# A change to a kernel

A Trainium2 kernel in raw Bass. Each change is traced through the code before it is run; then its result is given, and at the end why.

## The kernel

This version passes the check below. Parts that the changes do not touch are left out, as marked.

~~~python
from contextlib import ExitStack
import numpy as np
import concourse.bass as bass
from concourse import mybir
F32 = mybir.dt.float32
F32R = mybir.dt.float32r
BF16 = mybir.dt.bfloat16
I16 = mybir.dt.int16
I32 = mybir.dt.int32
U32 = mybir.dt.uint32
ALU = mybir.AluOpType
ACT = mybir.ActivationFunctionType
AX = mybir.AxisListType.X
N, D = 3125, 256
RT, NT = 100, 32
GT, NG = 4, 8
GC = RT * GT
NP = RT * NT
LASTROWS = N - RT * (NT - 1)
KD = D // 128
EC, NCH = 125, 400
UC = 4
NU = NCH // UC
ITC = 2 * UC
NIT = NU // 2
UE = UC * EC
# ... lines 27 to 36 stand in the diff
EXACT = 256
STEPS = 6
EPS = 1e-5
HEADS0, DH0 = 8, 32
HEADS1, DH1 = 8, 64
INNER = HEADS1 * DH1
E0, E1, HID1 = 6, 8, 682
HCH = [(k * 128, min(128, HID1 - k * 128)) for k in range((HID1 + 127) // 128)]
TOP = 2
NBLK = (NP * TOP + E1 * 127) // 128
NBLK += NBLK % 2
MUL = 64
NEG = -1e30
START = 16
def wait_alone(eng, sem, value, passed):
    eng.wait_ge(sem, START + value)
    eng.sem_inc(passed, 1)
def build(nc, A, out, debug=None):
    top = ExitStack()
    names = [0]
    held = []
    def sems(*wanted):
        got = [nc.alloc_semaphore(name=n) for n in wanted]
        engines = (nc.gpsimd, nc.sync, nc.scalar, nc.vector, nc.tensor)
        for n, (sem, name) in enumerate(zip(got, wanted)):
            if "gathered" not in name:
                engines[n % len(engines)].sem_inc(sem, START)
        nc.all_engine_barrier()
        held.extend(got)
        return got
    def phase(f, *args):
        f(nc, *args)
        if held:
            nc.clear_and_free_semaphores(held)
            held.clear()
            nc.all_engine_barrier()
    def sb(ctx, name, shape, dt=F32):
        names[0] += 1
        return ctx.enter_context(nc.sbuf_tensor(f"{name}_{names[0]}", shape, dt))
    with top:
        x_rows = sb(top, "x_rows", [RT, NT, D])
        ident = sb(top, "ident", [128, 128])
        iota_w = sb(top, "iota_w", [EC, W])
        src_t = sb(top, "src_t", [EC, NCH], I32)
        rel0 = sb(top, "rel0", [EC, NCH])
        base_row = sb(top, "base_row", [1, NU], I32)
        rounds_t = sb(top, "rounds_t", [1, 1], I32)
        eps_t = sb(top, "eps_t", [128, 1])
        crowded_t = sb(top, "crowded_t", [1, 1], I32)
        bank = [top.enter_context(nc.psum_tensor(f"bank{k}", [128, 512], F32)) for k in range(8)]
        h_dram = nc.dram_tensor("h_dram", (NP, D), F32).ap()
# ... lines 88 to 95 stand in the diff
              base_dram, span_dram, ea8_dram)
        tables = (src_t, rel0, base_row, rounds_t, iota_w)
        with ExitStack() as ctx:
            nf = sb(ctx, "nf", [128, KD, NP])
            phase(norm_transpose, "n0", sems, sb, x_rows, ident, eps_t, bank, nf, False)
            with ExitStack() as ctx_mix:
# ... lines 102 to 108 stand in the diff
        if debug == "l0a":
            return store_rows(nc, sems, x_rows, out)
        with ExitStack() as ctx:
            xt = sb(ctx, "xt", [128, KD, NP])
            phase(norm_transpose, "n1", sems, sb, x_rows, ident, eps_t, bank, xt, False)
            phase(expert_mlp, A, sems, sb, bank, xt, x_rows)
        if debug == "l0":
            return store_rows(nc, sems, x_rows, out)
        with ExitStack() as ctx:
            xt = sb(ctx, "xt", [128, KD, NP])
            wcomb = sb(ctx, "wcomb", [128, KD, D])
            phase(norm_transpose, "n2", sems, sb, x_rows, ident, eps_t, bank, xt, True)
            phase(galerkin_and_nodes, A, sems, sb, bank, xt, wcomb, h_dram)
            phase(edge_convolution, A, sems, sb, bank, tables, ident, xt, wcomb, x_rows, h_dram, ea8_dram)
        if debug == "l1a":
            return store_rows(nc, sems, x_rows, out)
        with ExitStack() as ctx:
# ... lines 126 to 129 left out
            slot_i = sb(ctx, "slot_i", [RT, NT, TOP], I32)
            expert_i = sb(ctx, "expert_i", [1, NBLK], I32)
            with ExitStack() as ctx_w:
# ... lines 133 to 135 left out
                with ExitStack() as ctx_xt:
                    xt = sb(ctx_xt, "xt", [128, KD, NP])
                    phase(norm_transpose, "n3", sems, sb, x_rows, ident, eps_t, bank, xt, False, (mean_var, rstd),
                          lambda sp: load_experts(sp, A, w13, w2, w_in))
                    phase(route, "r1", A, sems, sb, bank, xt, False, E1, ("rw1",), (), None, picked, weight)
                phase(dispatch, sems, sb, bank, x_rows, mean_var, rstd, picked, slot_i, expert_i, x_slots)
                phase(expert_swiglu, sems, sb, bank, ident, expert_i, x_slots, y_slots, w13, w2, w_in)
            phase(combine, sems, sb, x_rows, slot_i, weight, y_slots)
        store_rows(nc, sems, x_rows, out)
def store_rows(nc, sems, x_rows, out):
    stored, = sems("out_stored")
    with nc.Block() as block:
        @block.sync
        def _(sp):
            sp.dma_start(out[0:RT * (NT - 1), :].rearrange("(t p) d -> p t d", p=RT),
                         x_rows[:, 0:NT - 1, :]).then_inc(stored, 16)
            sp.dma_start(out[RT * (NT - 1):N, :], x_rows[0:LASTROWS, NT - 1, :]).then_inc(stored, 16)
            sp.wait_ge(stored, START + 32)
def setup(nc, A, sems, sb, x_rows, ident, iota_w, src_t, rel0, base_row, rounds_t, eps_t,
          base_dram, span_dram, ea8_dram):
    (x_in, edges_in, ident_zero, ident_done, iota_done, conv, mm_done, mm_stored, bc_loaded,
# ... lines 157 to 160 left out
    with ExitStack() as ctx:
        dst_t = sb(ctx, "dst_t", [EC, NCH], I32)
        dst_f = sb(ctx, "dst_f", [EC, NCH])
        dst_c = sb(ctx, "dst_c", [NU, UE], I32)
        dst_cf = sb(ctx, "dst_cf", [NU, UE])
        lo = sb(ctx, "lo", [NU, 1])
        hi = sb(ctx, "hi", [NU, 1])
# ... lines 168 to 174 left out
        iota_i = sb(ctx, "iota_i", [EC, W], I32)
        ea = sb(ctx, "ea", [128, NCH * EC // EP])
        ea_parts = [sb(ctx, f"ea_part{m}", [128, NCH * EC // EP], F32R) for m in range(PARTS)]
        with nc.Block() as block:
            @block.scalar
            def _(act):
                act.dma_start(ea[:, :], A["ea8"].rearrange("a (p n) -> (a p) n", p=EP)).then_inc(ea_in, 16)
                act.wait_ge(ea_in, START + 16)
                nc.scalar.activation(ea_parts[0][:, :], ea[:, :], ACT.Copy).then_inc(ea_high, 1)
                for at, part, ready in ((0, 0, ea_high), (16, 0, ea_high), (8, 1, ea_low)):
                    act.wait_ge(ready, START + 1)
                    act.dma_start(ea8_dram[at:at + 8, :].rearrange("a (p n) -> (a p) n", p=EP), ea_parts[part][:, :].bitcast(F32))\
                       .then_inc(ea_stored, 16)
                act.wait_ge(ea_stored, START + 48)
            @block.sync
            def _(sp):
                sp.dma_start(dst_t[:, :], A["dst_t"]).then_inc(edges_in, 16)
                sp.dma_start(dst_c[:, :], A["dst_c"]).then_inc(edges_in, 16)
                sp.dma_start(src_t[:, :], A["src_t"]).then_inc(edges_in, 16)
                sp.dma_start(x_rows[:, :, :], A["x_rows"]).then_inc(x_in, 16)
                sp.wait_ge(mm_done, START + 1)
                sp.dma_start(base_dram.rearrange("(p j) -> p j", j=1), lo[:, :]).then_inc(mm_stored, 16)
# ... lines 197 to 203 left out
            def _(pool):
                nc.gpsimd.memset(ident[:, :], 0.0).then_inc(ident_zero, 1)
                nc.gpsimd.iota(iota_i[:, :], pattern=[[1, W]], base=0, channel_multiplier=0).then_inc(iota_done, 1)
                nc.gpsimd.iota(starts_i[:, :], pattern=[[W, MAXROUNDS]], base=0, channel_multiplier=0).then_inc(iota_done, 1)
                pool.wait_ge(ident_zero, START + 1)
                nc.gpsimd.affine_select(out=ident[:, :], in_=ident[:, :], compare_op=ALU.not_equal, fill=1.0,
                                        base=0, pattern=[[-1, 128]], channel_multiplier=1).then_inc(ident_done, 1)
            @block.vector
            def _(dve):
                nc.vector.memset(eps_t[:, :], EPS)
                dve.wait_ge(iota_done, START + 2)
                nc.vector.tensor_copy(iota_w[:, :], iota_i[:, :])
                nc.vector.tensor_copy(starts[:, :], starts_i[:, :]).then_inc(conv, 1)
                dve.wait_ge(edges_in, START + 48)
                nc.vector.tensor_copy(dst_f[:, :], dst_t[:, :]).then_inc(conv, 1)
                nc.vector.tensor_copy(dst_cf[:, :], dst_c[:, :]).then_inc(conv, 1)
# ... lines 220 to 238 left out
def norm_transpose(nc, tag, sems, sb, x_rows, ident, eps_t, bank, xt, by_vector, keep=None, prefetch=None):
# ... lines 240 to 251 left out
                def _(sp):
                    prefetch(sp)
# ... lines 254 to 280 left out
            def _(pe):
                with pe.Fori(0, NG) as g:
                    for j in range(GT):
                        pe.wait_ge(normed[j], START + g + 1)
                        pe.wait_ge(copied[j], START + g)
                        for k in range(KD):
                            ins = nc.tensor.transpose(bank[j][:, k * RT:(k + 1) * RT], xn[:, j, k * 128:(k + 1) * 128],
                                                      ident[0:RT, 0:RT])
                        ins.then_inc(turned[j], 1)
            @block.scalar
            def _(act):
                act.wait_ge(aggr_done, START + 1)
                nc.scalar.activation(std[:, :], mv[:, :, 1], ACT.Sqrt, bias=eps_t[0:RT, :], scale=1.0).then_inc(std_done, 1)
                with act.Fori(0, NG) as g:
                    for j in range(GT):
                        act.wait_ge(turned[j], START + g + 1)
                        nc.scalar.activation(xt[:, :, bass.ds(g * GC + j * RT, RT)],
                                             bank[j][:, 0:KD * RT].rearrange("p (k r) -> p k r", k=KD),
                                             ACT.Copy).then_inc(copied[j], 1)
def linear_attention(nc, A, sems, sb, bank, xt, mix):
# ... lines 301 to 304 left out
    NH = 128 // DH0
    with ExitStack() as ctx:
# ... lines 307 to 319 left out
        ones = sb(ctx, "ones", [RT, 128])
        zeros = sb(ctx, "zeros", [1, 512])
# ... lines 322 to 328 left out
        with nc.Block() as block:
            @block.sync
            def _(sp):
                for t, name in ((wkv, "wkv0"), (wq, "wq0"), (wo, "wo0")):
                    sp.dma_start(t[:, :, :], A[name].rearrange("(k p) n -> p k n", p=128)).then_inc(w_in, 16)
                for t, name in ((bk_bc, "L0_mix_bk"), (bv_bc, "L0_mix_bv")):
                    sp.dma_start(t[:, :], A[name].rearrange("(o n) -> o n", o=1).broadcast_to((RT, D))).then_inc(w_in, 16)
                for t, name in ((bq, "L0_mix_bq_t"), (bo, "L0_mix_bo_t")):
                    sp.dma_start(t[:, :], A[name]).then_inc(w_in, 16)
            @block.gpsimd
            def _(pool):
# ... lines 340 to 345 left out
                nc.gpsimd.affine_select(out=row_bias[:, 1:2], in_=row_bias[:, 1:2], compare_op=ALU.is_ge, fill=NEG,
                                        base=LASTROWS - 1, pattern=[[0, 1]], channel_multiplier=-1).then_inc(mask_done, 1)
# ... lines 348 to 351 left out
            def _(pe):
# ... lines 353 to 355 left out
                with pe.Fori(0, NG) as g:
# ... lines 357 to 363 left out
                    for j in range(GT):
# ... lines 365 to 372 left out
                        ins.then_inc(acc_mm, 1)
                nc.tensor.matmul(acc[:, :], zeros[:, 0:128], zeros[:, :], start=False, stop=True,
                                 skip_group_check=True).then_inc(zero_mm, 1)
                pe.wait_ge(bd_done, START + 1)
                with pe.Fori(0, NG) as g:
                    cols = bass.ds(g * GC, GC)
# ... lines 379 to 399 left out
            def _(dve):
                dve.wait_ge(w_in, START + 16 * 7)
                dve.wait_ge(mask_done, START + 6)
                def keys(g, last):
                    for j in range(GT):
                        n = g * GT + j
                        dve.wait_ge(kv_mm, START + n + 1)
                        dve.wait_ge(acc_mm, START + g * GT)
# ... lines 408 to 423 left out
                for f in range(KD):
                    for h in range(NH):
                        s = slice(h * DH0, (h + 1) * DH0)
# ... lines 427 to 429 left out
                with dve.Fori(0, NG) as g:
# ... lines 431 to 440 left out
                    for f in range(KD):
# ... lines 442 to 448 left out
                        ins = nc.vector.tensor_tensor(o_t[:, f, :], bank[2 + f][:, 0:GC], dn[:, f, :], ALU.mult)
                    ins.then_inc(o_done, 1)
            @block.scalar
            def _(act):
# ... lines 453 to 458 left out
                with act.Fori(0, NG) as g:
                    for f in range(KD):
                        n = g * KD + f
                        act.wait_ge(nd_mm, START + g * KD)
                        act.wait_ge(q_mm, START + n + 1)
                        act.wait_ge(qm_done, START + n + 1)
                        nc.scalar.activation(qr[:, f, :], bank[f][:, 0:GC], ACT.Relu, bias=bq[:, f:f + 1], scale=1.0)\
                          .then_inc(qr_done, 1)
                        nc.scalar.activation(qm[:, f, :], qm[:, f, :], ACT.Exp).then_inc(qe_done, 1)
                    for f in range(KD):
                        n = g * KD + f
# ... lines 470 to 665 stand in the diff
         "w_in bias t1_mm t1 h_mm h high low split w_high w_split nf_high nf_low msg_low a_in a chunk_mm msg "
         "r_mm hn_mm xn_mm z_mm r hn_used t n z blend nf passed").split()))
    NH = KT // HB
    AHEAD = 2
    HH = HN // 2
    with ExitStack() as ctx:
        w1 = sb(ctx, "w1", [128, KD, D])
        w2 = sb(ctx, "w2", [128, KD, D])
        wih = [sb(ctx, f"wih{m}", [128, KD, 3 * D], F32R) for m in range(PARTS)]
# ... lines 675 to 684 left out
        parts = sb(ctx, "parts", [128, PARTS, KT, D], F32R)
        stage = sb(ctx, "stage", [128, HB, D], F32R)
        a_cols = sb(ctx, "a_cols", [128, KT, GC], BF16)
# ... lines 688 to 692 left out
        with nc.Block() as block:
            @block.sync
            def _(sp):
                crowded = sp.value_load(crowded_t[0:1, 0:1], min_val=0, max_val=1)
                with sp.If(crowded < 1):
# ... lines 698 to 701 left out
                    sp.dma_start(b2_bc[:, :], A["L0_gnn_b2"].rearrange("(o n) -> o n", o=1).broadcast_to((128, D)))\
                      .then_inc(w_in, 16)
                    with sp.Fori(0, STEPS) as s:
                        with sp.Fori(0, NG) as g:
                            sp.wait_ge(a_done, START + (s * NG + g) * NH)
                            sp.dma_start(a_cols[:, :, :], a_dram[bass.ds(g, 1), :, :, :].rearrange("o p k c -> (o p) k c"))\
                              .then_inc(a_in, 16)
                    sp.wait_ge(a_done, START + STEPS * NG * NH)
                    sp.dma_start(a_cols[:, :, :], a_dram[0, :, :, :]).then_inc(a_in, 16)
            @block.gpsimd
            def _(pool):
                crowded = pool.value_load(crowded_t[0:1, 0:1], min_val=0, max_val=1)
# ... lines 714 to 726 left out
            def _(pe):
                crowded = pe.value_load(crowded_t[0:1, 0:1], min_val=0, max_val=1)
                with pe.If(crowded < 1):
                    pe.wait_ge(w_in, START + 16 * 8)
                    pe.wait_ge(w_split, START + 2)
                    with pe.Fori(0, STEPS) as s:
# ... lines 733 to 752 left out
                        with pe.Fori(0, NG // 2) as i:
                            for b in range(2):
                                n = s * NG + i * 2 + b
                                pe.wait_ge(msg_low, START + n * KD)
                                for c in range(NH):
                                    wide = a_wide[(b * NH + c) % 2]
                                    pe.wait_ge(split, START + s * NH + c + 1)
# ... lines 760 to 791 left out
            def _(dve):
                crowded = dve.value_load(crowded_t[0:1, 0:1], min_val=0, max_val=1)
                with dve.If(crowded < 1):
# ... lines 795 to 807 left out
                    with dve.Fori(0, STEPS) as s:
# ... lines 809 to 819 left out
                        with dve.Fori(0, NG // 2) as i:
                            for b in range(2):
                                g = i * 2 + b
                                cols = bass.ds(g * GC, GC)
# ... lines 824 to 887 left out
def gated_graph_by_edges(nc, A, sems, sb, bank, tables, nf, h_dram, crowded_t):
    src_t, rel0, base_row, rounds_t, iota_w = tables
# ... lines 890 to 896 left out
    with ExitStack() as ctx:
# ... lines 898 to 908 left out
        base = sb(ctx, "base", [1, NU], I32)
        idx = sb(ctx, "idx", [EC, 2, UC], I32)
        rows = [sb(ctx, f"rows{j}", [EC, D]) for j in range(ITC)]
        hot = sb(ctx, "hot", [EC, 2, UC, W])
# ... lines 913 to 930 left out
        with nc.Block() as block:
# ... lines 932 to 974 left out
            def _(pe):
                crowded = pe.value_load(crowded_t[0:1, 0:1], min_val=0, max_val=1)
                with pe.If(crowded > 0):
# ... lines 978 to 981 left out
                    with pe.Fori(0, STEPS) as s:
                        wait_alone(pe, nf_done, s * NG, passed)
                        with pe.Fori(0, NG) as g:
                            q = s * NG + g
                            cols = bass.ds(g * GC, GC)
# ... lines 987 to 1000 left out
                        with pe.Fori(0, rounds) as r:
                            wait_alone(pe, reset, pe.snap(resets, min_val=0, max_val=STEPS * MAXROUNDS), passed)
                            with pe.Fori(0, NIT) as i:
                                its = count(pe, reg)
                                for b in range(2):
                                    pe.wait_ge(hot_ready[b], START + its + i + 1)
                                    pe.wait_ge(added, START + (its + i) * 2)
                                    for j in range(UC):
                                        pe.wait_ge(gathered[b * UC + j], i * 16 + 16)
                                        for k in range(KD):
                                            ins = nc.tensor.matmul(p_sum[b][:, k * W:(k + 1) * W],
                                                                   rows[b * UC + j][:, k * 128:(k + 1) * 128],
                                                                   hot[:, b, j, :], start=(j == 0 and k == 0), stop=(j == UC - 1),
                                                                   skip_group_check=True)
# ... lines 1015 to 1018 left out
                        with pe.Fori(0, NG) as g:
                            cols = bass.ds(g * GC, GC)
# ... lines 1021 to 1037 left out
            def _(dve):
                crowded = dve.value_load(crowded_t[0:1, 0:1], min_val=0, max_val=1)
                with dve.If(crowded > 0):
# ... lines 1041 to 1045 left out
                    with dve.Fori(0, STEPS) as s:
# ... lines 1047 to 1057 left out
                        with dve.Fori(0, rounds) as r:
                            wait_alone(dve, tab, dve.snap(tabs, min_val=0, max_val=1 << 20), passed)
                            with dve.Fori(0, NIT) as i:
# ... lines 1061 to 1068 left out
                                for b in range(2):
                                    at = dve.value_load(base[0:1, bass.ds(i * 2 + b, 1)], min_val=0, max_val=NP)
# ... lines 1071 to 1134 left out
            def _(act):
                with act.Fori(0, NG) as g:
                    for j in range(GT):
                        t = g * GT + j
                        act.wait_ge(turned, START + t - 1)
                        nc.scalar.activation(s_t[:, j % 2, :, :], a_t[:, :, bass.ds(t * RT, RT)], ACT.Copy).then_inc(staged, 1)
# ... lines 1141 to 1151 left out
            def _(dve):
                with dve.Fori(0, NG) as g:
                    for j in range(GT):
                        dve.wait_ge(turned, START + g * GT + j + 1)
                        row = x_rows[:, bass.ds(g * GT + j, 1), :].rearrange("p a d -> p (a d)")
                        nc.vector.tensor_tensor(row, row, bank[j][0:RT, 0:D], ALU.add).then_inc(added, 1)
def route(nc, tag, A, sems, sb, bank, xt, hidden, count, w_names, b_names, gates=None, picked=None, wt=None):
    (w_in, hid_mm, hid_done, lg_mm, lg_done, step, ex_done, staged, top_done, gate_done) = sems(*(f"{tag}_{s}" for s in (
        "w_in hid_mm hid lg_mm lg step exp staged top gate").split()))
# ... lines 1161 to 1171 left out
        at = sb(ctx, "at", [RT, NT, 8], U32)
        at_f = sb(ctx, "at_f", [RT, NT, 8]) if picked is None else picked
        iota_i = sb(ctx, "iota8i", [RT, 8], I32)
# ... lines 1175 to 1179 left out
            def _(sp):
                sp.wait_ge(step, START + 1)
                sp.dma_start(w1[:, :, :], A[w_names[0]].rearrange("(k p) n -> p k n", p=128)).then_inc(w_in, 16)
                if hidden:
                    sp.dma_start(w2[:, :], A[w_names[1]]).then_inc(w_in, 16)
                    sp.dma_start(b1[:, :], A[b_names[0]].rearrange("(p o) -> p o", o=1)).then_inc(w_in, 16)
                    sp.dma_start(b2[:, 0:count], A[b_names[1]].rearrange("(o n) -> o n", o=1).broadcast_to((RT, count)))\
                      .then_inc(w_in, 16)
            @block.gpsimd
            def _(pool):
                nc.gpsimd.iota(iota_i[:, :], pattern=[[1, 8]], base=0, channel_multiplier=0).then_inc(staged, 1)
# ... lines 1191 to 1229 left out
                def then(ins):
                    n[0] += 1
                    ins.then_inc(step, 1)
                    dve.wait_ge(step, START + n[0])
# ... lines 1234 to 1291 left out
        ones = sb(ctx, "ones", [1, RT])
# ... lines 1293 to 1296 left out
            def _(sp):
                for t, name in zip(w, ("L0_ffn_expert_w1", "L0_ffn_expert_w2", "L0_ffn_expert_w3")):
                    for e in range(E0):
                        sp.dma_start(t[:, e, :, :], A[name][e].rearrange("(k p) n -> p k n", p=128)).then_inc(w_in, 16)
                for t, name in ((b1, "L0_ffn_expert_b1_t"), (b2, "L0_ffn_expert_b2_t")):
                    sp.dma_start(t[:, :, :], A[name]).then_inc(w_in, 16)
                sp.dma_start(b3[:, :, :], A["L0_ffn_expert_b3"].rearrange("(o e) n -> o e n", o=1)).then_inc(w_in, 16)
# ... lines 1304 to 1383 left out
        zeros = sb(ctx, "zeros", [1, 512])
# ... lines 1385 to 1559 left out
    src_t, rel0, base_row, rounds_t, iota_w = tables
# ... lines 1561 to 1573 left out
        base = sb(ctx, "base", [1, NU], I32)
# ... lines 1575 to 1586 left out
        hot = sb(ctx, "hot", [EC, 2, UC, 4, W])
# ... lines 1588 to 1789 left out
                def split(q, b):
                    dve.wait_ge(silu_done, START + q + 1)
                    dve.wait_ge(w_mm, START + q * UC - UC)
                    nc.vector.tensor_copy(hid[:, b, :], hid_raw[:, b, :]).then_inc(hid_high, 1)
                    dve.wait_ge(hid_high, START + q + 1)
                    nc.vector.tensor_tensor(hid[64:, b, :], hid_raw[64:, b, :], hid[64:, b, :], ALU.subtract).then_inc(hid_done, 1)
# ... lines 1796 to 1887 left out
        before = sb(ctx, "before", [RT, RT])
        ones = sb(ctx, "ones", [RT, RT])
# ... lines 1890 to 1893 left out
        ends = [sb(ctx, f"ends{c}", [RT, 8]) for c in range(2)]
# ... lines 1895 to 1925 left out
            def _(pe):
                pe.wait_ge(iota_done, START + 2)
                pe.wait_ge(step, START + 9)
                nc.tensor.matmul(p_before[0:RT, 0:8], before[:, :], sums[1][:, NT - 1, :], start=True, stop=True)
                nc.tensor.matmul(p_all[0:RT, 0:8], ones[:, :], sums[1][:, NT - 1, :], start=True, stop=True).then_inc(mm, 1)
# ... lines 1931 to 1933 left out
                def then(ins):
                    n[0] += 1
                    ins.then_inc(step, 1)
                    dve.wait_ge(step, START + n[0])
# ... lines 1938 to 1986 left out
def expert_swiglu(nc, sems, sb, bank, ident, expert_i, x_slots, y_slots, w13, w2, w_in):
    (x_in_0, x_in_1, xt_mm, xt_done, h1_mm, h3_mm, s_done, g_done, gt_mm, gt_done, y_mm, y_done, y_out_0, y_out_1, passed) = sems(*(
        "e_" + s for s in "x_in_0 x_in_1 xt_mm xt h1_mm h3_mm s g gt_mm gt y_mm y y_out_0 y_out_1 passed".split()))
    x_in, y_out = (x_in_0, x_in_1), (y_out_0, y_out_1)
    NH = len(HCH)
# ... lines 1992 to 2215 left out
def kernel(**inputs):
# ... lines 2217 to 2220 left out
    args = {k[3:]: nc.dram_tensor(k, v.shape, mybir.dt.from_np(v.dtype), kind="ExternalInput").ap()
# ... lines 2222 to 2226 left out
~~~

## The check

Each version is built for the chip and then run in the instruction-level simulator with its race detector on. The run must end, and the outputs must be finite and agree with the reference within bounds. A version can fail by a data race, a semaphore race, a deadlock, NaN or inf, wrong values, a read of memory that it has not written, or a refusal by the build. The simulator fills memory that was never written with NaN and refuses most reads of bytes that still belong to an earlier tile.

## Change 1, to the kernel above

~~~diff
--- before.py
+++ after.py
@@ -27,10 +27,13 @@
 W = 80
 MAXROUNDS = -(-N // W)
 NW_COLS = NP + W
-PC = 2
-NPAIR = NCH // PC
 KT = NP // 128
-KB = 5
+DH, HALVES = 20, 2
+DW = DH * HALVES
+NDT = NP // DW
+TT = NDT // NG // 2
+TC = TT * DW
+RING = 4
 HB = 5
 HN = NP // (KT // HB)
 PARTS = 2
@@ -88,8 +91,8 @@
         base_dram = nc.dram_tensor("base_dram", (NU,), F32).ap()
         span_dram = nc.dram_tensor("span_dram", (NU,), F32).ap()
         a_dram = nc.dram_tensor("a_dram", (NG, 128, KT, GC), BF16).ap()
-        pair_dram = [nc.dram_tensor(f"pair_{e}_dram", (NPAIR,), F32).ap() for e in ("lo", "hi")]
-        range_dram = nc.dram_tensor("range_dram", (NT, 2), I32).ap()
+        chunk_dram = [nc.dram_tensor(f"chunk_{e}_dram", (NCH,), F32).ap() for e in ("lo", "hi")]
+        range_dram = nc.dram_tensor("range_dram", (NDT, 2), I32).ap()
         ea8_dram = nc.dram_tensor("ea8_dram", (3 * 8, NCH * EC), F32).ap()
         x_slots, y_slots = (nc.dram_tensor(f"{e}_slots", (NBLK * 128, D), F32).ap() for e in "xy")
         phase(setup, A, sems, sb, x_rows, ident, iota_w, src_t, rel0, base_row, rounds_t, eps_t,
@@ -102,7 +105,7 @@
                 mix = sb(ctx_mix, "mix", [128, KD, NP])
                 phase(linear_attention, A, sems, sb, bank, nf, mix)
                 phase(add_transposed, "mix", sems, bank, sb, ident, x_rows, mix)
-            phase(adjacency, A, sems, sb, bank, src_t, a_dram, pair_dram, range_dram, crowded_t, x_slots)
+            phase(adjacency, A, sems, sb, bank, src_t, a_dram, chunk_dram, range_dram, crowded_t, x_slots)
             phase(gated_graph, A, sems, sb, bank, nf, a_dram, crowded_t)
             phase(gated_graph_by_edges, A, sems, sb, bank, tables, nf, h_dram, crowded_t)
             phase(add_transposed, "gnn", sems, bank, sb, ident, x_rows, nf)
@@ -470,196 +473,207 @@
                         act.wait_ge(out_mm, START + n + 1)
                         nc.scalar.activation(mix[:, f, bass.ds(g * GC, GC)], bank[(4, 7)[f]][:, 0:GC], ACT.Identity,
                                              bias=bo[:, f:f + 1], scale=1.0).then_inc(mix_done, 1)
-def adjacency(nc, A, sems, sb, bank, src_t, a_dram, pair_dram, range_dram, crowded_t, x_slots):
-    (edges_in, iota_done, step, pairs_out, pairs_in, range_out, range_in, tile_iota, zeros, hot_0, hot_1, used_0, used_1,
-     acc_mm, cols_done, squared, stored, bad_mm, slots_out, passed) = sems(*("a_" + s for s in (
-         "edges_in iota step pairs_out pairs_in range_out range_in tile_iota zeros hot_0 hot_1 used_0 used_1 "
-         "acc_mm cols squared stored bad_mm slots_out passed").split()))
-    hot_done, used = (hot_0, hot_1), (used_0, used_1)
-    BANKS = ((3, 4, 0, 1, 2), (3, 4, 5, 6, 7))
-    NBANK = len(BANKS[0])
-    ORDER = (2, 3, 4, 0, 1)
+def adjacency(nc, A, sems, sb, bank, src_t, a_dram, chunk_dram, range_dram, crowded_t, x_slots):
+    (edges_in, iota_done, step, ends_done, chunks_out, chunks_in, tiles_done, range_out, range_in, zeros, table_done, hot_done, used,
+     acc_mm, cols_done, stored_0, stored_1, bad_done, bad_mm, slots_out, passed) = sems(*("a_" + s for s in (
+         "edges_in iota step ends chunks_out chunks_in tiles range_out range_in zeros table hot used "
+         "acc_mm cols stored_0 stored_1 bad bad_mm slots_out passed").split()))
+    stored = (stored_0, stored_1)
     with ExitStack() as ctx:
-        dst_t = sb(ctx, "dst_t", [EC, NCH], I32)
-        dst_f = sb(ctx, "dst_f", [EC, NCH])
-        src_f = sb(ctx, "src_f", [EC, NCH])
-        dst_p = sb(ctx, "dst_p", [NU, NPAIR // NU, PC * EC], I32)
-        dst_pf = sb(ctx, "dst_pf", [NU, NPAIR // NU, PC * EC])
-        ends = sb(ctx, "ends", [NU, 2, NPAIR // NU])
-        ends_bc = sb(ctx, "ends_bc", [NT, 2, NPAIR])
-        up_i = sb(ctx, "up_i", [NT, NPAIR], I32)
-        up = sb(ctx, "up", [NT, NPAIR])
-        down = sb(ctx, "down", [NT, NPAIR])
-        tile_i = sb(ctx, "tile_i", [NT, 2], I32)
-        tile_at = sb(ctx, "tile_at", [NT, 2])
-        meets = sb(ctx, "meets", [NT, NPAIR])
-        first = sb(ctx, "first", [NT, 1])
-        last = sb(ctx, "last", [NT, 1])
-        range_i = sb(ctx, "range_i", [NT, 2], I32)
-        ranges = sb(ctx, "ranges", [1, NT, 2], I32)
-        iota_i = sb(ctx, "iota_i", [EC, RT], I32)
-        iota_t = sb(ctx, "iota_t", [EC, RT])
-        iota_s = sb(ctx, "iota_s", [EC, NP], I16)
-        hot_dst = sb(ctx, "hot_dst", [EC, PC, RT], BF16)
-        hot_src = [sb(ctx, f"hot_src{c}", [EC, NP], BF16) for c in range(PC)]
-        nil = sb(ctx, "nil", [1, KB * RT], BF16)
-        squares = sb(ctx, "squares", [128, KT, RT], BF16)
-        a_cols = sb(ctx, "a_cols", [128, KT, GC], BF16)
-        square_sum = sb(ctx, "square_sum", [128, NT])
-        bad = sb(ctx, "bad", [128, NT])
-        bad_row = sb(ctx, "bad_row", [128, 1])
+        iota_at = sb(ctx, "iota_at", [EC, HALVES * KT * DH], I16)
+        tile_at = sb(ctx, "tile_at", [EC, NDT])
+        edge_at = sb(ctx, "edge_at", [EC, NCH])
+        hot_lo = sb(ctx, "hot_lo", [EC, NCH, 128], BF16)
+        ranges = sb(ctx, "ranges", [1, NDT, 2], I32)
+        nil = sb(ctx, "nil", [1, KT * DH], BF16)
         ones = sb(ctx, "ones", [128, 1])
         no_rows = sb(ctx, "no_rows", [128, D])
-        p_bad = bank[0]
+        with ExitStack() as ctx_tab:
+            iota_i = sb(ctx_tab, "iota_i", [EC, 128], I32)
+            iota_lo = sb(ctx_tab, "iota_lo", [EC, 128], BF16)
+            src_lo_i = sb(ctx_tab, "src_lo_i", [EC, NCH], I32)
+            src_lo = sb(ctx_tab, "src_lo", [EC, NCH], BF16)
+            src_hi_i = sb(ctx_tab, "src_hi_i", [EC, NCH], I32)
+            src_hi = sb(ctx_tab, "src_hi", [EC, NCH])
+            dst_t = sb(ctx_tab, "dst_t", [EC, NCH], I32)
+            dst_f = sb(ctx_tab, "dst_f", [EC, NCH])
+            dst_p = sb(ctx_tab, "dst_p", [NU, UC, EC], I32)
+            dst_pf = sb(ctx_tab, "dst_pf", [NU, UC, EC])
+            ends = sb(ctx_tab, "ends", [NU, 2, UC])
+            ends_bc = sb(ctx_tab, "ends_bc", [NDT, 2, NCH])
+            up_i = sb(ctx_tab, "up_i", [NDT, NCH], I32)
+            up = sb(ctx_tab, "up", [NDT, NCH])
+            down = sb(ctx_tab, "down", [NDT, NCH])
+            meets = sb(ctx_tab, "meets", [NDT, NCH])
+            bounds_i = sb(ctx_tab, "bounds_i", [NDT, 2], I32)
+            bounds = sb(ctx_tab, "bounds", [NDT, 2])
+            tile_i = sb(ctx_tab, "tile_i", [EC, NDT], I32)
+            first = sb(ctx_tab, "first", [NDT, 1])
+            last = sb(ctx_tab, "last", [NDT, 1])
+            range_i = sb(ctx_tab, "range_i", [NDT, 2], I32)
+            with nc.Block() as block:
+                @block.sync
+                def _(sp):
+                    sp.dma_start(dst_p[:, :, :], A["dst_c"].rearrange("u (c e) -> u c e", e=EC)).then_inc(edges_in, 16)
+                    sp.dma_start(dst_t[:, :], A["dst_t"]).then_inc(edges_in, 16)
+                    sp.wait_ge(ends_done, START + 2)
+                    for k in range(2):
+                        sp.dma_start(chunk_dram[k].rearrange("(u c) -> u c", u=NU), ends[:, k, :]).then_inc(chunks_out, 16)
+                    sp.wait_ge(chunks_out, START + 32)
+                    for k in range(2):
+                        sp.dma_start(ends_bc[:, k, :], chunk_dram[k].rearrange("(o c) -> o c", o=1).broadcast_to((NDT, NCH)))\
+                          .then_inc(chunks_in, 16)
+                    sp.wait_ge(tiles_done, START + 2)
+                    sp.dma_start(range_dram, range_i[:, :]).then_inc(range_out, 16)
+                    sp.wait_ge(range_out, START + 16)
+                    sp.dma_start(ranges[:, :, :], range_dram.rearrange("(o t) k -> o t k", o=1)).then_inc(range_in, 16)
+                    sp.wait_ge(range_in, START + 16)
+                @block.gpsimd
+                def _(pool):
+                    nc.gpsimd.iota(iota_i[:, :], pattern=[[1, 128]], base=0, channel_multiplier=0)
+                    nc.gpsimd.iota(up_i[:, :], pattern=[[1, NCH]], base=1, channel_multiplier=0)
+                    nc.gpsimd.iota(bounds_i[:, :], pattern=[[DW, 2]], base=0, channel_multiplier=DW)
+                    nc.gpsimd.iota(tile_i[:, :], pattern=[[-DW * KT, NDT]], base=0, channel_multiplier=0)
+                    nc.gpsimd.iota(iota_at[:, :].rearrange("p (h k c) -> p h k c", h=HALVES, k=KT),
+                                   pattern=[[DH * KT, HALVES], [1, KT], [KT, DH]], base=0, channel_multiplier=0).then_inc(iota_done, 1)
+                    nc.gpsimd.memset(nil[:, :], 0.0)
+                    nc.gpsimd.memset(ones[:, :], 1.0)
+                    nc.gpsimd.memset(no_rows[:, :], 0.0).then_inc(zeros, 1)
+                @block.vector
+                def _(dve):
+                    n = [0]
+                    def then(ins):
+                        ins.then_inc(step, 1)
+                        n[0] += 1
+                        dve.wait_ge(step, START + n[0])
+                    nc.vector.tensor_scalar(src_lo_i[:, :], src_t[:, :], 127, None, ALU.bitwise_and)
+                    then(nc.vector.tensor_scalar(src_hi_i[:, :], src_t[:, :], 7, None, ALU.arith_shift_right))
+                    nc.vector.tensor_copy(src_lo[:, :], src_lo_i[:, :])
+                    nc.vector.tensor_copy(src_hi[:, :], src_hi_i[:, :])
+                    dve.wait_ge(edges_in, START + 32)
+                    nc.vector.tensor_copy(dst_f[:, :], dst_t[:, :])
+                    then(nc.vector.tensor_copy(dst_pf[:, :, :], dst_p[:, :, :]))
+                    nc.vector.tensor_reduce(ends[:, 0, :], dst_pf[:, :, :], AX, ALU.min).then_inc(ends_done, 1)
+                    nc.vector.tensor_reduce(ends[:, 1, :], dst_pf[:, :, :], AX, ALU.max).then_inc(ends_done, 1)
+                    dve.wait_ge(iota_done, START + 1)
+                    nc.vector.tensor_copy(iota_lo[:, :], iota_i[:, :])
+                    nc.vector.tensor_copy(tile_at[:, :], tile_i[:, :])
+                    nc.vector.tensor_copy(bounds[:, :], bounds_i[:, :])
+                    nc.vector.scalar_tensor_tensor(out=edge_at[:, :], in0=dst_f[:, :], scalar=float(KT), in1=src_hi[:, :],
+                                                   op0=ALU.mult, op1=ALU.add)
+                    then(nc.vector.tensor_copy(up[:, :], up_i[:, :]))
+                    def table(part):
+                        cut = slice(part * (NCH // 5), (part + 1) * (NCH // 5))
+                        nc.vector.tensor_tensor(
+                            hot_lo[:, cut, :],
+                            iota_lo[:, :].rearrange("p (o w) -> p o w", o=1).broadcast_to((EC, NCH // 5, 128)),
+                            src_lo[:, cut].rearrange("p (c o) -> p c o", o=1).broadcast_to((EC, NCH // 5, 128)),
+                            ALU.is_equal).then_inc(table_done, 1)
+                    table(0)
+                    dve.wait_ge(chunks_in, START + 32)
+                    then(nc.vector.tensor_scalar(down[:, :], up[:, :], -1.0, float(NCH + 1), ALU.mult, ALU.add))
+                    then(nc.vector.tensor_scalar(meets[:, :], ends_bc[:, 0, :], bounds[:, 1:2], None, ALU.is_lt))
+                    then(nc.vector.scalar_tensor_tensor(out=meets[:, :], in0=ends_bc[:, 1, :], scalar=bounds[:, 0:1],
+                                                        in1=meets[:, :], op0=ALU.is_ge, op1=ALU.mult))
+                    nc.vector.tensor_tensor(up[:, :], up[:, :], meets[:, :], ALU.mult)
+                    then(nc.vector.tensor_tensor(down[:, :], down[:, :], meets[:, :], ALU.mult))
+                    nc.vector.tensor_reduce(last[:, :], up[:, :], AX, ALU.max)
+                    then(nc.vector.tensor_reduce(first[:, :], down[:, :], AX, ALU.max))
+                    then(nc.vector.tensor_scalar(first[:, :], first[:, :], -1.0, float(NCH), ALU.mult, ALU.add))
+                    then(nc.vector.tensor_scalar(first[:, :], first[:, :], float(NCH - 1), None, ALU.min))
+                    then(nc.vector.scalar_tensor_tensor(out=last[:, :], in0=first[:, :], scalar=1.0, in1=last[:, :],
+                                                        op0=ALU.add, op1=ALU.max))
+                    nc.vector.tensor_copy(range_i[:, 0:1], first[:, :]).then_inc(tiles_done, 1)
+                    nc.vector.tensor_copy(range_i[:, 1:2], last[:, :]).then_inc(tiles_done, 1)
+                    for part in range(1, 5):
+                        table(part)
+        hot_at = sb(ctx, "hot_at", [EC, RING, HALVES * KT * DH], BF16)
+        a_cols = [sb(ctx, f"a_cols{b}", [128, KT, TC], BF16) for b in range(2)]
+        edge_sum = sb(ctx, "edge_sum", [128, NDT * HALVES])
+        bad = sb(ctx, "bad", [128, NDT * HALVES])
+        bad_row = sb(ctx, "bad_row", [128, 1])
+        p_bad = bank[7]
         def tile_range(eng, t):
             return [eng.value_load(ranges[0:1, bass.ds(t, 1), k:k + 1].rearrange("p a b -> p (a b)"), min_val=k,
-                                   max_val=NPAIR - 1 + k) for k in range(2)]
-        def cols(j, i):
-            return (a_cols[:, i * KB:(i + 1) * KB, j * RT:(j + 1) * RT],
-                    bank[BANKS[j % 2][i]][:, 0:KB * RT].rearrange("p (k r) -> p k r", k=KB))
+                                   max_val=NCH - 1 + k) for k in range(2)]
         with nc.Block() as block:
             @block.sync
             def _(sp):
-                sp.dma_start(dst_p[:, :, :], A["dst_c"].rearrange("u (q e) -> u q e", e=PC * EC)).then_inc(edges_in, 16)
-                sp.dma_start(dst_t[:, :], A["dst_t"]).then_inc(edges_in, 16)
-                sp.wait_ge(step, START + 3)
-                for k in range(2):
-                    sp.dma_start(pair_dram[k].rearrange("(u q) -> u q", u=NU), ends[:, k, :]).then_inc(pairs_out, 16)
-                sp.wait_ge(pairs_out, START + 32)
-                for k in range(2):
-                    sp.dma_start(ends_bc[:, k, :], pair_dram[k].rearrange("(o c) -> o c", o=1).broadcast_to((NT, NPAIR)))\
-                      .then_inc(pairs_in, 16)
-                sp.wait_ge(step, START + 13)
-                sp.dma_start(range_dram, range_i[:, :]).then_inc(range_out, 16)
-                sp.wait_ge(range_out, START + 16)
-                sp.dma_start(ranges[:, :, :], range_dram.rearrange("(o t) k -> o t k", o=1)).then_inc(range_in, 16)
-                sp.wait_ge(zeros, START + 1)
                 sp.dma_start(x_slots.rearrange("(b p) d -> p b d", p=128),
                              no_rows[:, :].rearrange("p (o d) -> p o d", o=1).broadcast_to((128, NBLK, D))).then_inc(slots_out, 16)
                 with sp.Fori(0, NG) as g:
-                    sp.wait_ge(cols_done, START + (g * GT + GT) * NBANK)
-                    sp.dma_start(a_dram[bass.ds(g, 1), :, :, :].rearrange("o p k c -> (o p) k c"), a_cols[:, :, :])\
-                      .then_inc(stored, 16)
-                sp.wait_ge(stored, START + NG * 16)
+                    for b in range(2):
+                        sp.wait_ge(cols_done, START + (g * 2 * TT + b * TT + TT) * HALVES)
+                        sp.dma_start(a_dram[bass.ds(g, 1), :, :, b * TC:(b + 1) * TC].rearrange("o p k c -> (o p) k c"),
+                                     a_cols[b][:, :, :]).then_inc(stored[b], 16)
+                for b in range(2):
+                    sp.wait_ge(stored[b], START + NG * 16)
                 sp.wait_ge(slots_out, START + 16)
-            @block.gpsimd
-            def _(pool):
-                nc.gpsimd.iota(up_i[:, :], pattern=[[1, NPAIR]], base=1, channel_multiplier=0)
-                nc.gpsimd.iota(tile_i[:, :], pattern=[[RT, 2]], base=0, channel_multiplier=RT)
-                nc.gpsimd.iota(iota_i[:, :], pattern=[[1, RT]], base=0, channel_multiplier=0)
-                nc.gpsimd.iota(iota_s[:, :], pattern=[[1, NP]], base=0, channel_multiplier=0).then_inc(iota_done, 1)
-                nc.gpsimd.memset(nil[:, :], 0.0)
-                nc.gpsimd.memset(ones[:, :], 1.0)
-                nc.gpsimd.memset(no_rows[:, :], 0.0).then_inc(zeros, 1)
             @block.vector
             def _(dve):
-                n = [0]
-                def then(ins):
-                    ins.then_inc(step, 1)
-                    n[0] += 1
-                    dve.wait_ge(step, START + n[0])
-                dve.wait_ge(edges_in, START + 32)
-                dve.wait_ge(iota_done, START + 1)
-                nc.vector.tensor_copy(dst_f[:, :], dst_t[:, :])
-                nc.vector.tensor_copy(src_f[:, :], src_t[:, :])
-                nc.vector.tensor_copy(iota_t[:, :], iota_i[:, :]).then_inc(tile_iota, 1)
-                nc.vector.tensor_copy(up[:, :], up_i[:, :])
-                nc.vector.tensor_copy(tile_at[:, :], tile_i[:, :])
-                then(nc.vector.tensor_copy(dst_pf[:, :, :], dst_p[:, :, :]))
-                then(nc.vector.tensor_reduce(ends[:, 0, :], dst_pf[:, :, :], AX, ALU.min))
-                then(nc.vector.tensor_reduce(ends[:, 1, :], dst_pf[:, :, :], AX, ALU.max))
-                dve.wait_ge(pairs_in, START + 32)
-                then(nc.vector.tensor_scalar(down[:, :], up[:, :], -1.0, float(NPAIR + 1), ALU.mult, ALU.add))
-                then(nc.vector.tensor_scalar(meets[:, :], ends_bc[:, 0, :], tile_at[:, 1:2], None, ALU.is_lt))
-                then(nc.vector.scalar_tensor_tensor(out=meets[:, :], in0=ends_bc[:, 1, :], scalar=tile_at[:, 0:1],
-                                                    in1=meets[:, :], op0=ALU.is_ge, op1=ALU.mult))
-                nc.vector.tensor_tensor(up[:, :], up[:, :], meets[:, :], ALU.mult)
-                then(nc.vector.tensor_tensor(down[:, :], down[:, :], meets[:, :], ALU.mult))
-                nc.vector.tensor_reduce(last[:, :], up[:, :], AX, ALU.max)
-                then(nc.vector.tensor_reduce(first[:, :], down[:, :], AX, ALU.max))
-                then(nc.vector.tensor_scalar(first[:, :], first[:, :], -1.0, float(NPAIR), ALU.mult, ALU.add))
-                then(nc.vector.tensor_scalar(first[:, :], first[:, :], float(NPAIR - 1), None, ALU.min))
-                then(nc.vector.scalar_tensor_tensor(out=last[:, :], in0=first[:, :], scalar=1.0, in1=last[:, :],
-                                                    op0=ALU.add, op1=ALU.max))
-                then(nc.vector.tensor_copy(range_i[:, 0:1], first[:, :]))
-                then(nc.vector.tensor_copy(range_i[:, 1:2], last[:, :]))
-                dve.wait_ge(range_in, START + 16)
-                dve.wait_ge(zeros, START + 1)
                 visits = dve.alloc_register("a_visits_dve")
                 dve.reg_mov(visits, 0)
                 with dve.Fori(0, NG) as g:
-                    for j in range(GT):
-                        t = g * GT + j
+                    for j in range(2 * TT):
+                        t = g * (2 * TT) + j
                         lo, hi = tile_range(dve, t)
-                        wait_alone(dve, tile_iota, t + 1, passed)
                         with dve.Fori(lo, hi) as u:
-                            v = dve.snap(visits, min_val=0, max_val=NT * NPAIR)
-                            for c in range(PC):
-                                col = bass.ds(u * PC + c, 1)
-                                dve.wait_ge(used[c], START + v)
-                                nc.vector.tensor_scalar(hot_dst[:, c, :], iota_t[:, :], dst_f[:, col], None, ALU.is_equal)
-                                nc.vector.tensor_scalar(hot_src[c][:, :], iota_s[:, :], src_f[:, col], None, ALU.is_equal)\
-                                  .then_inc(hot_done[c], 1)
+                            v = dve.snap(visits, min_val=0, max_val=NDT * NCH)
+                            dve.wait_ge(used, START + v - (RING - 1))
+                            nc.vector.tensor_scalar(hot_at[:, bass.ds(v & (RING - 1), 1), :].rearrange("p o c -> p (o c)"),
+                                                    iota_at[:, :], edge_at[:, bass.ds(u, 1)], tile_at[:, bass.ds(t, 1)],
+                                                    ALU.subtract, ALU.is_equal).then_inc(hot_done, 1)
                             dve.reg_add(visits, visits, 1)
-                        nc.vector.tensor_scalar(iota_t[:, :], iota_t[:, :], float(RT), None, ALU.add).then_inc(tile_iota, 1)
-                dve.wait_ge(squared, START + NT)
-                then(nc.vector.tensor_scalar(bad[:, :], square_sum[:, :], float(EXACT * EXACT), None, ALU.is_ge))
-                then(nc.vector.tensor_reduce(bad_row[:, :], bad[:, :], AX, ALU.max))
+                dve.wait_ge(cols_done, START + NDT * HALVES)
+                nc.vector.tensor_scalar(bad[:, :], edge_sum[:, :], float(EXACT), None, ALU.is_ge).then_inc(bad_done, 1)
+                dve.wait_ge(bad_done, START + 1)
+                nc.vector.tensor_reduce(bad_row[:, :], bad[:, :], AX, ALU.max).then_inc(bad_done, 1)
                 dve.wait_ge(bad_mm, START + 1)
-                then(nc.vector.tensor_scalar(bad[0:1, 0:1], p_bad[0:1, 0:1], 0.5, None, ALU.is_ge))
-                then(nc.vector.tensor_copy(crowded_t[:, :], bad[0:1, 0:1]))
+                nc.vector.tensor_scalar(bad[0:1, 0:1], p_bad[0:1, 0:1], 0.5, None, ALU.is_ge).then_inc(bad_done, 1)
+                dve.wait_ge(bad_done, START + 3)
+                nc.vector.tensor_copy(crowded_t[:, :], bad[0:1, 0:1])
             @block.tensor
             def _(pe):
-                pe.wait_ge(range_in, START + 16)
                 pe.wait_ge(zeros, START + 1)
                 visits = pe.alloc_register("a_visits_pe")
                 pe.reg_mov(visits, 0)
                 def counts(t, j):
                     lo, hi = tile_range(pe, t)
-                    banks = BANKS[j % 2]
-                    pe.wait_ge(cols_done, START + (t - 1) * NBANK)
-                    for i in ORDER:
-                        if i < 2:
-                            pe.wait_ge(cols_done, START + (t - 1) * NBANK + i + 1)
-                        nc.tensor.matmul(bank[banks[i]][:, 0:KB * RT], nil[:, 0:128], nil[:, :], start=True, stop=False,
-                                         skip_group_check=True)
+                    to = [bank[(j % 2) * HALVES + h][:, 0:KT * DH] for h in range(HALVES)]
+                    pe.wait_ge(cols_done, START + (t - 1) * HALVES)
+                    for h in range(HALVES):
+                        nc.tensor.matmul(to[h], nil[:, 0:128], nil[:, :], start=True, stop=False, skip_group_check=True)
                     with pe.Fori(lo, hi) as u:
-                        v = pe.snap(visits, min_val=0, max_val=NT * NPAIR)
-                        for c in range(PC):
-                            pe.wait_ge(hot_done[c], START + v + 1)
-                            for i in ORDER:
-                                for k in range(KB):
-                                    at = (i * KB + k) * 128
-                                    ins = nc.tensor.matmul(bank[banks[i]][:, k * RT:(k + 1) * RT], hot_src[c][:, at:at + 128],
-                                                           hot_dst[:, c, :], start=False, stop=False, skip_group_check=True)
-                            ins.then_inc(used[c], 1)
+                        v = pe.snap(visits, min_val=0, max_val=NDT * NCH)
+                        pe.wait_ge(hot_done, START + v + 1)
+                        for h in range(HALVES):
+                            hot = hot_at[:, bass.ds(v & (RING - 1), 1), h * KT * DH:(h + 1) * KT * DH].rearrange("p o c -> p (o c)")
+                            ins = nc.tensor.matmul(to[h], hot_lo[:, bass.ds(u, 1), :].rearrange("p o c -> p (o c)"), hot,
+                                                   start=False, stop=False, skip_group_check=True)
+                        ins.then_inc(used, 1)
                         pe.reg_add(visits, visits, 1)
-                    for i in ORDER:
-                        ins = nc.tensor.matmul(bank[banks[i]][:, 0:1], nil[:, 0:128], nil[:, 0:1], start=False, stop=True,
+                    for h in range(HALVES):
+                        ins = nc.tensor.matmul(to[h][:, 0:2], nil[:, 0:128], nil[:, 0:2], start=False, stop=True,
                                                skip_group_check=True)
                     ins.then_inc(acc_mm, 1)
                 with pe.Fori(0, NG) as g:
-                    for j in range(GT):
-                        counts(g * GT + j, j)
-                pe.wait_ge(cols_done, START + NT * NBANK)
-                pe.wait_ge(step, START + 15)
+                    for j in range(2 * TT):
+                        counts(g * (2 * TT) + j, j)
+                pe.wait_ge(bad_done, START + 2)
                 nc.tensor.matmul(p_bad[0:1, 0:1], bad_row[:, :], ones[:, :], start=True, stop=True).then_inc(bad_mm, 1)
             @block.scalar
             def _(act):
-                act.wait_ge(zeros, START + 1)
                 with act.Fori(0, NG) as g:
-                    for j in range(GT):
-                        t = g * GT + j
+                    for j in range(2 * TT):
+                        t = g * (2 * TT) + j
+                        b, at = j // TT, (j % TT) * DW
                         act.wait_ge(acc_mm, START + t + 1)
-                        act.wait_ge(stored, START + g * 16)
-                        act.wait_ge(squared, START + t - GT + 1)
-                        for i in range(NBANK):
-                            to, read = cols(j, i)
-                            nc.scalar.activation(to, read, ACT.Copy).then_inc(cols_done, 1)
-                        act.wait_ge(cols_done, START + (t + 1) * NBANK)
-                        act.wait_ge(squared, START + t)
-                        nc.scalar.activation(squares[:, :, :], a_cols[:, :, j * RT:(j + 1) * RT], ACT.Square,
-                                             accum_out=square_sum[:, bass.ds(t, 1)]).then_inc(squared, 1)
+                        if j % TT == 0:
+                            act.wait_ge(stored[b], START + g * 16)
+                        for h in range(HALVES):
+                            nc.scalar.activation(a_cols[b][:, :, at + h * DH:at + (h + 1) * DH],
+                                                 bank[(j % 2) * HALVES + h][:, 0:KT * DH].rearrange("p (k c) -> p k c", k=KT),
+                                                 ACT.Copy, accum_out=edge_sum[:, bass.ds(t * HALVES + h, 1)]).then_inc(cols_done, 1)
 def gated_graph(nc, A, sems, sb, bank, nf, a_dram, crowded_t):
     (w_in, bias_done, t1_mm, t1_done, h_mm, h_done, high, low, split, w_high, w_split, nf_high, nf_low, msg_low, a_in, a_done, chunk_mm, msg_done,
      r_mm, hn_mm, xn_mm, z_mm, r_done, hn_used, t_done, n_done, z_done, blend, nf_done, passed) = sems(*("d_" + s for s in (
~~~

### Trace

1. The diff, hunk by hunk.
   - Constants: `PC`, `NPAIR` and `KB` go. `DH=20`, `HALVES=2`, `DW=40`, `NDT=80`, `TT=5`, `TC=200` and `RING=4` come.
   - DRAM: `chunk_dram` is 2 x 400 fp32 and `range_dram` is (80, 2). The call follows suit.
   - Adjacency, block one: index arithmetic, `hot_lo` table, chunk ranges. Semaphores ends, chunks, tiles, table.
   - Adjacency, block two: a four-slot `hot_at` ring, banks 0-3 for counts, bank 7 for `p_bad`, two `a_cols` halves, `edge_sum` from the copy's accumulator. Semaphores hot, used, cols, stored_0/1, bad.

2. Semaphore unpacking. The left side has 13 variables up to `used`, and the string has 13 names up to `used`. Both then have 8 more, so they match. `table_done` and `passed` are never waited on, which is harmless if the block's end orders them (step 4).

3. Space, per partition. Outer: `x_rows` 32768, `nf` 25600, small tables about 4.5 KB, giving about 62.8 KB. Kept in adjacency: `hot_lo` 102400, `iota_at` 2000, `edge_at` 1600, `no_rows` 1024, `nil` 1000, `ranges` 640, `tile_at` 320, giving about 109 KB. The temporary set is about 23.6 KB, and the later set is 8000 + 20000 + 1284 = 29.3 KB. The peak is about 201 KB against about 208 KiB (the Trainium skill's SBUF page). It fits by more than 5 KiB.

4. Does the end of the first `nc.Block()` order everything? Block two has no wait for `hot_lo`, `edge_at`, `iota_at` or `ranges`, and `hot_at` and `a_cols` reuse the temporary bytes. In the unchanged `norm_transpose`, the last `copied` increments are beyond the printed waits (`START + g`, at most 7). The next phase reads `xt`, and `phase` clears semaphores straight after the block. The printed structure therefore relies on a block's end draining the engines. The DMAs here, all issued by sync, need explicit waits. `edges_in` 32 and `chunks_in` 32 are waited on by the vector engine, and `chunks_out`, `range_out` and `range_in` by sync. No transfer is left in flight into freed bytes.

5. Vector chain in block one. `then` counts: 1 `src_hi_i`, 2 `dst_pf`, 3 `up`, 4 `down`, 5 and 6 `meets`, 7 `down`, 8 `first`, 9 and 10 `first`, 11 `last`. Is any result read without a wait?
   - `src_lo_i` is written ahead of count 1 and read after it.
   - `dst_f` and `src_hi` precede count 2, and `edge_at` reads them after it.
   - `iota_lo`, `tile_at`, `bounds` and `edge_at` precede count 3.
   - `up` multiplied in place precedes count 7, and `last` precedes count 8.
   - VectorE is strict FIFO, so the later completion covers the earlier. The ends and tiles pairs are each waited to START+2. No gap appears.

6. Pool: one `iota_done` increment sits on the fifth iota. Each Q7 core takes its instructions in order and completion joins all eight, so the earlier iotas are finished. The memsets before `zeros` are covered the same way. No iota reads another's output.

7. Ranges. `dst_c` viewed as "u (c e)" with e=125 gives c=4, so chunk u*4+c matches the column of `dst_t`, as the old pair numbering did. `bounds[t]` = 40t, 40t+40. `up` runs 1..400 and `down` = 401-up.
   - Chunk 7 only: down 394, first 400-394 = 6? Chunk index 7 has up 8, so down is 393 and first is 7, last 8. The range is right, and the 394 belonged to index 6.
   - An empty tile 79: first 400 becomes 399, last max(400, 0) = 400. `value_load` limits are 399 and 400. It runs one chunk with an all-zero one-hot.

8. One-hot algebra. `edge_at = dst*25 + (src>>7)`, `tile_at = -1000t`. The test `iota_at - edge_at == -1000t` means `iota_at = (dst-40t)*25 + src_hi`. `iota_at` at (h, k, c) holds 500h + k + 25c, so h*20+c = dst-40t and k = src_hi. Its values 0..999 fit int16, and |78124| and |79000| are exact in fp32. Both pointer scalars are fp32, as VectorE requires. `hot_lo` compares `src & 127`, at most 127 and exact in bf16. Logical and shift operands are int32 in and out.

9. Operand forms. The ring slice `hot_at[:, ds, h*500:...]` merges a size-1 dim with stride 1000. The `ranges[0:1, ds(t,1), k:k+1]` rearrange in the kernel that passed already merges a size-1 dim whose stride does not match. The ring instruction has a register-held output and two register-held scalars. The Trainium skill gives no limit on that count or on registers, and 10 unrolled tiles replace 4. This remains a residual build doubt.

10. Ring. The vector engine waits `used >= START + v - 3`. Trips v=0..3 need at most 16 and pass. Trip v=4 needs 17, so visit 0, the last user of slot 0, is done. PE waits `hot_done >= START+v+1` and increments `used` on the h=1 matmul. Matmuls complete in order, so h=0 is finished too. Every slot is wholly written on 125 partitions before its read.

11. PSUM. Tile t uses banks (t%2)*2+h, with 500 fp32 columns, under 512. The nil matmul with `start=True` writes all 128 partitions and clears that bank's bits, and later matmuls add. Before tile t, PE waits `cols_done >= START+(t-1)*2`: t=0 needs 14, t=2 needs 18 (tile 0's two copies), t=79 needs 172 (tiles 0..77). ScalarE reads tile t only after `acc_mm` t+1. Could they meet in a bank? Ten tiles per g keeps parity, so PE is then at most in the other two banks. Bank 7 is touched only by `p_bad`, with `bad_mm` between writer and reader.

12. Copy out. Columns: b = j//5, at = (j%5)*40, plus h*20+c. With b*200 added this is dst - 400g for t=10g+j. Sync for g=0 waits 10 then 20 copies, and for g=7 150 then 160. ScalarE refills half b after `stored[b] >= START+16g`, so one store per semaphore is in flight and a partial count cannot mislead. The DRAM slices are disjoint and each store is awaited at the end.

13. Accumulator. `ACT.Copy` with `accum_out` writes fp32 `edge_sum`. The Trainium skill's activation-table page says the accumulator output works the same whichever table is read. All 160 columns are written before `cols_done` 160 is waited on. A sum under 256 bounds each count under 256, so bf16 storage is exact. The old test was a different bound with the same purpose. About 320 edges per 20 destinations over 128 partitions stay far below 256.

14. Tail. `bad_done`: 1 compare, 2 reduce, PE waits 2, then `bad_mm`, 3, and the vector engine waits 3 before `crowded_t`. The rewrite of `bad[0:1, 0:1]` follows the reduce through `bad_mm`. There is no cycle. The last copy relies on the block's end, as in step 4.

15. Weighing. No printed line breaks order, layout or values. The riskiest new access is PE's read of ring slot `v & 3`, closed by `dve.wait_ge(used, START + v - (RING - 1))` together with `hot_done`. Residual doubt lies with the builder: register count and dynamic operands. The forecast is a pass.

Verdict before the run: it passes the check (chance of passing: 82 in 100).

### Result

The version passed the check. It also gave the right result on a Trainium2 chip.

## Why change 1 passed

A near version failed with a semaphore race:

~~~text
SemaphoreRace: Activation (I-11271) waits for semaphore $115 a_stored >= 32, which can be met by SP (I-1214) (incremented it to 32) and also by SP (I-1226) (incremented it to 48): on hardware the wait may pass after either.
~~~

From that version to this one:

~~~diff
--- before.py
+++ after.py
@@ -476,7 +476,8 @@
 def adjacency(nc, A, sems, sb, bank, src_t, a_dram, chunk_dram, range_dram, crowded_t, x_slots):
     (edges_in, iota_done, step, ends_done, chunks_out, chunks_in, tiles_done, range_out, range_in, zeros, table_done, hot_done, used,
-     acc_mm, cols_done, stored, bad_done, bad_mm, slots_out, passed) = sems(*("a_" + s for s in (
+     acc_mm, cols_done, stored_0, stored_1, bad_done, bad_mm, slots_out, passed) = sems(*("a_" + s for s in (
          "edges_in iota step ends chunks_out chunks_in tiles range_out range_in zeros table hot used "
-         "acc_mm cols stored bad bad_mm slots_out passed").split()))
+         "acc_mm cols stored_0 stored_1 bad bad_mm slots_out passed").split()))
+    stored = (stored_0, stored_1)
     with ExitStack() as ctx:
         iota_at = sb(ctx, "iota_at", [EC, HALVES * KT * DH], I16)
@@ -605,6 +606,7 @@
                         sp.wait_ge(cols_done, START + (g * 2 * TT + b * TT + TT) * HALVES)
                         sp.dma_start(a_dram[bass.ds(g, 1), :, :, b * TC:(b + 1) * TC].rearrange("o p k c -> (o p) k c"),
-                                     a_cols[b][:, :, :]).then_inc(stored, 16)
-                sp.wait_ge(stored, START + NG * 2 * 16)
+                                     a_cols[b][:, :, :]).then_inc(stored[b], 16)
+                for b in range(2):
+                    sp.wait_ge(stored[b], START + NG * 16)
                 sp.wait_ge(slots_out, START + 16)
             @block.vector
@@ -668,5 +670,5 @@
                         act.wait_ge(acc_mm, START + t + 1)
                         if j % TT == 0:
-                            act.wait_ge(stored, START + (g * 2 + b - 1) * 16)
+                            act.wait_ge(stored[b], START + g * 16)
                         for h in range(HALVES):
                             nc.scalar.activation(a_cols[b][:, :, at + h * DH:at + (h + 1) * DH],
~~~

`a_cols` has two halves. ScalarE can reach the refill of one while SP may still be storing both, so the refill wait must not be one that either store can meet.

In the near version both halves incremented `stored`. At g=1, b=0 ScalarE waited for START + (2 - 1) * 16 = 32. By then all 20 copies of g=0 had been issued. SP could therefore have issued the b=0 store after 10 copies and the b=1 store after 20. The message names exactly this: Activation's wait for `a_stored >= 32` can be met by SP's I-1214 (to 32) or by I-1226 (to 48). The two instructions are likely those two stores.

The rule is in the message and on the Trainium skill's DMA page. A DMA raises its semaphore in up to 16 separate parts, so two in flight on one semaphore can fill a count before the earlier one has landed.

Here `act.wait_ge(stored[b], START + g * 16)` counts only stores of half b. The next store of that half needs `cols_done` from copies placed after this wait, so only one store per semaphore is ever in flight. At g=1, b=0 the wait is still 32, and only the first b=0 store can meet it. SP's final waits ask 16 + 128 = 144 of each semaphore.

The trace in hindsight. The forecast was right. Step 12 decided it: "one store per semaphore is in flight and a partial count cannot mislead". Step 15 ranked the `hot_at` ring as riskiest, while the near run failed at the stores; step 12 had closed that risk. Step 7 first wrote "down 394, first 400-394 = 6"; for index 7, down is 401 - 8 = 393 and first is 7, as the same step then corrected. Step 8 says VectorE requires fp32 pointer scalars; the Trainium skill requires only that the two share a dtype, which they do here, so its conclusion stands. Step 4 inferred that a block's end drains the engines, and the pass agrees with it. Step 9's doubt about register-held operands and register count is settled for the build. Step 13's figure of about 320 edges is an average, since the inputs are not printed.

To carry over. When a change splits a stored buffer into halves whose DMAs can overlap, check that each store which increments a refill wait's semaphore without being counted by that wait is ordered after the wait, or after the stores that the wait counts. One semaphore per half, with the half's next store held behind the wait, achieves this here.
